# A change to a kernel

A Trainium2 kernel in raw Bass. Each change is traced through the code before it is run; then its result is given, and at the end why.

## The inputs

The reference program's inputs, by name, type and shape:

~~~text
x: float32 [16, 128, 256]
ctx_2048: float32 [16, 128, 256]
mask_BxSxS2_ff0: float32 [16, 128, 128]
g_xattn: float32 [4]
g_ffn: float32 [4]
L0_xattn_Wq: float32 [512, 256]
L0_xattn_Wk: float32 [256, 64]
L0_xattn_Wv: float32 [256, 64]
L0_xattn_Wsk: float32 [256, 64]
L0_xattn_Wsv: float32 [256, 64]
L0_xattn_Wo: float32 [256, 256]
L0_ffn_router_w: float32 [8, 256]
L0_ffn_w1: float32 [8, 256, 128]
L0_ffn_w2: float32 [8, 256, 128]
L0_ffn_w3: float32 [8, 128, 256]
L1_xattn_gamma: float32 []
L1_ffn_gate_w: float32 [8, 256]
L1_ffn_expert_w: float32 [8, 256, 256]
L1_ffn_expert_b: float32 [8, 256]
L2_xattn_wq: float32 [256, 256]
L2_xattn_bq: float32 [256]
L2_xattn_wk: float32 [256, 256]
L2_xattn_bk: float32 [256]
L2_xattn_wv: float32 [256, 256]
L2_xattn_bv: float32 [256]
L2_xattn_wo: float32 [256, 256]
L2_xattn_bo: float32 [256]
L2_ffn_factors: float32 [8, 256, 256]
L2_ffn_bias: float32 [256]
L3_ffn_w12: float32 [8, 256, 256]
L3_ffn_w3: float32 [8, 256, 128]
L3_ffn_router_w: float32 [8, 256]
L3_ffn_expert_bias: float32 [8]
L3_ffn_sw1: float32 [1024, 256]
L3_ffn_sw2: float32 [1024, 256]
L3_ffn_sw3: float32 [256, 1024]
~~~

## The kernel

This version passes the check below. Parts that the changes do not touch are left out, as marked.

~~~python
import numpy as np
from contextlib import ExitStack
import concourse.bass as bass
from concourse import mybir
F32 = mybir.dt.float32
BF16 = mybir.dt.bfloat16
F32R = mybir.dt.float32r
U32 = mybir.dt.uint32
I32 = mybir.dt.int32
ALU = mybir.AluOpType
ACT = mybir.ActivationFunctionType
AX = mybir.AxisListType
NB = 16
T = 128
C = 256
# ... lines 16 to 34 left out
TOP_E = 8
# ... lines 36 to 40 left out
    def __init__(self, sem, per, credit=0, base=0):
        self.sem, self.per, self.credit = sem, per, base + credit
        self.given = credit
    def at(self, item, k):
        return item * self.per + (k + self.credit)
def bass_program(nc, a, out, n_stages=8):
    ctx = ExitStack()
    with ctx:
# ... lines 49 to 55 left out
        def bank(n, k=1):
            return psum[:, 512 * n:512 * (n + k)]
        x = sb("x", [128, NB, C])
        ident = sb("ident", [128, 128])
        identb = sb("identb", [128, 128], BF16)
# ... lines 61 to 66 left out
        x_done = Flag(sem("x_done"), 1)
# ... lines 68 to 89 left out
        PT = sb("PT", [128, 12 * 512])
# ... lines 91 to 104 left out
        rden = sb("rden", [128, 512])
        bc_sb = sb("bc_sb", [128, 512])
# ... lines 107 to 110 left out
        arena = sb("arena", [128, 10240 + 3904])
        tail = arena[:, 10240:]
# ... lines 113 to 123 left out
        staging = PT[:, 0:4096]
# ... lines 125 to 127 left out
        half = sb("half", [128, 2, 9])
# ... lines 129 to 142 left out
        qop = ext0[0:120, 0:6144].rearrange("p (s h n) -> p s h n", s=3, h=8)
        xparts_at = here()
        xparts = sb("xparts", [128, 2, 3, C], BF16)
# ... lines 146 to 153 stand in the diff
        mxp2 = sb("mxp2", [128, 2, 3, 8], BF16)
        gg = sb("gg", [128, 1])
        cnat = sb("cnat", [128, 2, C])
# ... lines 157 to 174 left out
        q_tmp = sb("q_tmp", [128, C])
        qpad = sb("qpad", [128, 16, 32])
        qT4 = qT0[:].rearrange("p j b g q -> p (j b g q)").bitcast(F32).rearrange("p (s g t) -> p s g t", s=2, g=4)
        kT4 = k_parts[:].rearrange("p s c h r -> p (s c h r)").bitcast(F32).rearrange("p (s g t) -> p s g t", s=2, g=4)
        v4 = tail[:, 0:1024].rearrange("p (s h w) -> p s h w", s=2, h=16)
# ... lines 180 to 191 left out
        def over(at, name, shape, dt=F32):
# ... lines 193 to 320 left out
        def ff_flags(s):
# ... lines 322 to 327 left out
            if s == 3:
                names += [("route", 7, 0), ("tanh", 1, 0), ("mparts", 4, 0), ("mxT_psum", 1, 0), ("mxT", 1, 0), ("pv", 1, 0)]
# ... lines 330 to 339 left out
        count_psum, table_ready, zeroed = sem("count_psum"), sem("table_ready"), sem("zeroed")
# ... lines 341 to 349 left out
        combined7, summed7 = Flag(combined.sem, 1, 0, NB), Flag(summed.sem, 1, 0, NB)
        tile_flags = ["xT_psum", "xT", "xTl", "up", "silu", "uh", "qT_psum", "hh", "hl", "pvT", "pvc"]
        stage_flags(1, [(n, 1, 0) for n in tile_flags], N_TILES)
# ... lines 353 to 359 stand in the diff
        stage_flags(4, LN + [("ctx_loaded0", 16, 0), ("ctx_loaded1", 16, 0), ("msk_loaded0", 32, 0), ("msk_loaded1", 32, 0), ("msk", 2, 0), ("quant", 6, 0), ("xT_psum", 1, 0), ("xT", 1, 0), ("q_psum", 1, 0), ("k_psum", 1, 0),
                             ("qdve", 3, 0), ("k", 2, 0), ("qT_psum", 1, 0), ("qT", 1, 0), ("sq", 1, 0), ("mx", 2, 0), ("mparts", 4, 0),
                             ("mxT_psum", 1, 0), ("mxT", 1, 0), ("st", 1, 0), ("p", 2, 2), ("pv", 1, 0), ("pvc", 1, 0), ("pvT", 1, 0), ("rden", 1, 0), ("on", 1, 0),
                             ("oquant", 6, 0), ("oT_psum", 1, 0), ("oT", 1, 0), ("y", 1, 0), ("fin", 2, 0)])
# ... lines 364 to 367 left out
        class TileLoop:
            def __init__(self, st, base, names, weights, buffers):
# ... lines 370 to 372 left out
                self.wh, self.wl = weights
# ... lines 374 to 380 left out
        ends[0] = (x_done.sem, NB)
# ... lines 382 to 385 left out
        for n, s in enumerate((2, 4, 6)):
            ends[s] = (x_done.sem, NB * (n + 2))
# ... lines 388 to 391 left out
            for b in range(2):
                sp.dma_start(ctxT[:, b], a["ctxT"][:, b]).then_inc(f[0, f"ctx_loaded{b}"].sem, 16)
        def s0_sp(sp):
# ... lines 395 to 422 stand in the diff
            if t >= 2:
                dve.wait_ge(fr_xn.sem, fr_xn.at(t - 2, 1))
            nc.vector.bn_stats(stats[:, sl], x[:, t]).then_inc(fr_stats.sem, 1)
# ... lines 426 to 436 left out
        def front_apply(act, t):
# ... lines 438 to 441 left out
            nc.scalar.activation(xn1[:, t % 4], x[:, t], ACT.Identity, scale=rstd[:, sl], bias=nmr[:, t % 2]).then_inc(fr_xn.sem, 1)
        def front_transpose(pe, t):
# ... lines 444 to 448 left out
            for c in range(NC):
                o = nc.tensor.transpose(bank(0)[:, 256 + 128 * c:256 + 128 * (c + 1)], xn1[:, t % 4, 128 * c:128 * (c + 1)], ident[:])
            o.then_inc(fr_xT_psum.sem, 1)
        def front_copy(act, t):
            act.wait_ge(fr_xT_psum.sem, fr_xT_psum.at(t, 1))
            nc.scalar.copy(xnT1[:], bank(0)[:, 256:512].rearrange("p (c t) -> p c t", c=NC)).then_inc(fr_xT.sem, 1)
# ... lines 455 to 464 left out
        def front_tanh(act, q):
            act.wait_ge(route.sem, route.at(q, 3))
            nc.scalar.activation(th[:, :, 0:1], dl[:], ACT.Tanh, scale=0.5).then_inc(th_ready.sem, 1)
        def front_places(pe, q):
# ... lines 469 to 475 left out
            nc.tensor.matmul(o[:, 8:16], onesb[:], hot2[:, 2 * q], start=False, stop=True, skip_group_check=True).then_inc(place_psum.sem, 1)
        def front_route(dve, q, k, gate):
# ... lines 478 to 496 left out
            elif k == 4:
                o = V.tensor_tensor(hot, bc(iota8[:].unsqueeze(1).unsqueeze(1), both), bc(idf[:].unsqueeze(3), both), ALU.is_equal)
# ... lines 499 to 507 left out
            elif k == 7:
                dve.wait_ge(place_psum.sem, place_psum.at(q, 1))
                o = V.tensor_tensor(place[:], bank(0)[:, 272:288].rearrange("p (u e) -> p u e", u=2), bc(region0.unsqueeze(1), [128, 2, TOP_E]), ALU.add)
            elif k == 8:
                o = V.tensor_tensor(ohs[:], hot, bc(place[:].unsqueeze(2), both), ALU.mult)
# ... lines 513 to 516 left out
            elif k == 11:
                dve.wait_ge(th_ready.sem, th_ready.at(q, 1))
                o = V.tensor_scalar(wk_all[:, 2 * q:2 * q + 2, 0:1], th[:, :, 0:1], half[:, 1, gate:gate + 1], half[:, 0, gate:gate + 1], ALU.mult, ALU.add)
            elif k == 12:
                o = V.tensor_scalar(wk_all[:, 2 * q:2 * q + 2, 1:2], th[:, :, 0:1], half[:, 0, gate:gate + 1], half[:, 0, gate:gate + 1], ALU.mult, ALU.add)
# ... lines 522 to 528 stand in the diff
                                        in_=xn1[:, t % 4], in_offset=None).then_inc(scattered[t % 4], 16)
        def front_count(dve):
            q = NB // 2
            dve.wait_ge(place_psum.sem, place_psum.at(q - 1, 1))
            with nc.allow_low_precision(reason="counts of at most 16"):
                nc.vector.tensor_reduce(earlier[:], hot2[:].rearrange("p t e -> p e t"), axis=AX.X, op=ALU.add).then_inc(count_psum, 1)
        def front_count_pe(pe):
            pe.wait_ge(count_psum, 1)
            pe.wait_ge(route.sem, route.at(NB // 2 - 1, 8))
            nc.tensor.matmul(bank(0)[:, 304:312], onesb[:], earlier[:], start=True, stop=True, skip_group_check=True).then_inc(count_psum, 1)
        def front_table(dve, k, counts, base):
# ... lines 540 to 555 left out
            elif k == 5:
                o = V.tensor_tensor(tcmp[:, 0], bc(iota_t.unsqueeze(2), one), bc(upto[0:1].unsqueeze(1), one), ALU.is_ge)
            elif k == 6:
                o = V.tensor_tensor(tcmp[:, 1], tcmp[:, 0], bc(n_tiles[0:1, 2].unsqueeze(1), one), ALU.mult)
# ... lines 560 to 584 left out
        def unit_high(act, e):
            if e == 0:
                act.wait_ge(w_loaded[1], 16 * W13_PIECES)
            nc.scalar.copy(w1h[:, UNIT * e:UNIT * (e + 1)], arena[:, UNIT * e:UNIT * (e + 1)]).then_inc(w1_high, 1)
# ... lines 589 to 602 left out
        def weigh(act, t):
            act.wait_ge(gathered[t % 4], 32 * (t // 4 + 1))
            for k in range(2):
                nc.scalar.activation(got[:, t % 4, k], got[:, t % 4, k], ACT.Identity, scale=wk_all[:, t, k:k + 1]).then_inc(weighed.sem, 1)
# ... lines 607 to 651 left out
        def split3(V, eng, src, dst, res, fl, item, k0=0):
            if V is nc.gpsimd:
                plain(eng)
            V.tensor_copy(dst(0), src).then_inc(fl.sem, 1)
            eng.wait_ge(fl.sem, fl.at(item, k0 + 1))
            V.tensor_tensor(res, src, dst(0), ALU.subtract).then_inc(fl.sem, 1)
# ... lines 658 to 679 left out
        def s0_dve(dve):
            F = lambda n: f[0, n]
            V = nc.vector
            def wait(n, b, k):
                dve.wait_ge(F(n).sem, F(n).at(b, k))
# ... lines 685 to 689 left out
            def q_high(n, s):
                wait("qkv", n, 2)
                V.tensor_copy(qp(s, 0, 3), q_view(s).unsqueeze(2).to_broadcast([128, H0, 3, D0])).then_inc(F("qparts").sem, 1)
# ... lines 693 to 695 left out
            def q_low(n, s):
                wait("qparts", n, 2)
                V.tensor_copy(qp(s, 1, 2), rv.unsqueeze(2).to_broadcast([128, H0, 2, D0])).then_inc(F("qparts").sem, 1)
                wait("qparts", n, 3)
                V.tensor_tensor(qp(s, 5, 1).rearrange("p h o d -> p h (o d)"), rv, qp(s, 1, 1).rearrange("p h o d -> p h (o d)"), ALU.subtract).then_inc(F("qparts").sem, 1)
            def normalise(p):
                wait("pvT", p, 1)
                pv = bank(2).rearrange("p (m w) -> p m w", w=32)
                V.reciprocal(rden[:, 0:32].rearrange("p (m u) -> p m u", u=2), pv[:, :, 16:18]).then_inc(F("rden").sem, 1)
                wait("rden", p, 1)
                V.tensor_tensor(o_n[:].rearrange("p q h -> p (q h)").rearrange("p (m u d) -> p m u d", u=2, d=D0),
                                pv[:, :, 0:16].rearrange("p m (u d) -> p m u d", u=2),
                                rden[:, 0:32].rearrange("p (m u) -> p m u", u=2).unsqueeze(3).to_broadcast([128, 16, 2, D0]), ALU.mult).then_inc(F("on").sem, 1)
            def update(p):
                wait("y", p, 1)
                V.scalar_tensor_tensor(x[:, p], bank(2)[:, 0:C], gates[:, 0:1], x[:, p], ALU.mult, ALU.add).then_inc(x_done.sem, 1)
            def maxima(b, k):
# ... lines 713 to 715 left out
                src = bank(4, 2).rearrange("p (e c) -> p e c", e=2)[:, :, 0:m * w].rearrange("p e (j w) -> p e j w", w=w)
                V.tensor_reduce(mx0[:, u0:u0 + m].rearrange("p j e -> p e j"), src, axis=AX.X, op=ALU.max, negate=True).then_inc(F("mx").sem, 1)
            def split_maxima(b):
                wait("mx", b, 5)
                split3(V, dve, mx0[:].rearrange("p (q j) e -> p q e j", j=4), lambda r: mxp0[:, :, :, 4 * r:4 * r + 4],
                       mxr0[:].rearrange("p (q e j) -> p q e j", e=2, j=4), F("mparts"), b)
            def body(i, s, half_i):
# ... lines 723 to 783 left out
                if among(b):
                    wait("mxT_psum", b, 1)
                    V.tensor_copy(mxq0[:].rearrange("p b q -> p (b q)"), bank(4).bitcast(BF16)[:, 0:512]).then_inc(F("mxT").sem, 1)
# ... lines 787 to 789 left out
        def s0_act(act):
            F = lambda n: f[0, n]
            A = nc.scalar
            def wait(n, b, k):
                act.wait_ge(F(n).sem, F(n).at(b, k))
            def exponentials(p, r):
                wait("st", p, r + 1)
                A.activation(PT[:, 1024 * r:1024 * (r + 1)], bank(6, 2), ACT.Exp).then_inc(F("p").sem, 1)
            def copy_q(n, s, k):
                wait("qT_psum", n, k + 1)
                A.copy(qTs[s][:, 2 * k:2 * k + 2].rearrange("p j b g q -> p (j b g q)"), bank(2 - k).bitcast(BF16)).then_inc(F("qkT").sem, 1)
            def body(i, s, half_i):
# ... lines 802 to 805 left out
                if i == NB + 2:
                    act.wait_ge(x_done.sem, NB)
# ... lines 808 to 815 left out
                if among(pp):
                    wait("oT_psum", pp, 1)
                    A.copy(oT0[:], bank(2)[:, C:2 * C].rearrange("p (c t) -> p c t", c=NC)).then_inc(F("oT").sem, 1)
# ... lines 819 to 826 left out
                if among(m):
                    wait("xnT_psum", m, 1)
                    A.copy(xnT[:, s, :, 0:T], bank(0)[:, 0:C].rearrange("p (c t) -> p c t", c=NC)).then_inc(F("xnT").sem, 1)
                if among(n):
                    wait("kT_psum", n, 1)
                    A.copy(kTs[1 - s].rearrange("p j k -> p (j k)"), bank(1).bitcast(BF16)).then_inc(F("qkT").sem, 1)
                    copy_q(n, 1 - s, 0)
                if among(p):
                    wait("pv", p, 1)
                    A.copy(bc_sb[:].rearrange("p (g b q) -> p b g q", b=NQB, g=G0), bank(3).rearrange("p (b g q) -> p b g q", b=NQB, g=G0)).then_inc(F("pvc").sem, 1)
# ... lines 837 to 848 left out
            def wait(n, b, k):
                pe.wait_ge(F(n).sem, F(n).at(b, k))
# ... lines 851 to 948 left out
                    t.then_inc(F("pvT").sem, 1)
# ... lines 950 to 959 left out
                    t.then_inc(F("oT_psum").sem, 1)
# ... lines 961 to 994 left out
                    values(p, 1 - s, VALUE_TILES[2:6]).then_inc(F("pv").sem, 1)
# ... lines 996 to 1006 left out
        def s0_pool(pool):
# ... lines 1008 to 1010 left out
            def wait(n, b, k):
                pool.wait_ge(F(n).sem, F(n).at(b, k))
                plain(pool)
# ... lines 1014 to 1029 left out
            def place_values(b, s):
# ... lines 1031 to 1033 left out
                for k, (r0, c, blk, tiles) in enumerate(VALUE_ROWS):
                    if k:
                        wait("placed", b, k)
                    src = kv_f[32 * blk:32 * blk + 32, s, c, 64:128].rearrange("p (h d) -> p h d", d=D0)
# ... lines 1038 to 1065 left out
        def quant(dve, src, dst, sc, tmp, fl, item, k0, amax_done=False):
# ... lines 1067 to 1083 left out
        def s4_weight_quant(dve, i):
# ... lines 1085 to 1087 left out
            src, dst, tmp = wq_n[:, w, o], qw[:, w, o], qt_f[:]
# ... lines 1089 to 1170 left out
        def router_step(st, dve, p, s, k):
# ... lines 1172 to 1175 left out
            src = sel8 if st == 7 else lg
# ... lines 1177 to 1242 left out
        HALF = 4
# ... lines 1244 to 1423 left out
        def group_scatter(pool, gi, tiles=range(4), slots=()):
# ... lines 1425 to 1427 left out
            for u in tiles:
# ... lines 1429 to 1432 left out
                src = xnD[:, n, u % 2] if n < HALF else xnR[:, way_pos(n), u % 2]
# ... lines 1434 to 1440 left out
        def group_count_pe(pe):
            pe.wait_ge(count_psum, 3)
            pe.wait_ge(r7_lg.sem, r7_lg.at(3, 1))
            nc.tensor.matmul(bank(1)[:, 0:8], onesb[:], earlier[:], start=True, stop=True, skip_group_check=True).then_inc(count_psum, 1)
# ... lines 1445 to 1503 left out
        def s7_act(act):
            F = lambda n: f[7, n]
            def high(b, i):
                act.wait_ge(F("h").sem, F("h").at(b, i + 1))
                nc.scalar.copy(hTh[:, i % 4], hTf[:, i % 4]).then_inc(F("hh").sem, 1)
# ... lines 1509 to 1614 left out
        def tiles_sp(sp, L):
            def load(j):
                if j < N_TILES:
                    sl = j % 8
                    if j >= 8:
                        sp.wait_ge(L.t_psum.sem, L.t_psum.at(j - 8, 1))
                    row = sp.value_load(table[0:1, 0, j:j + 1], min_val=0, max_val=TOP_E * REGION + (TOP_E - 1) * T)
                    sp.dma_start(L.xt[:, sl], xs[bass.ds(row, T)]).then_inc(xt_in[sl], 16)
# ... lines 1623 to 1635 left out
        def tiles_pe(pe, L):
# ... lines 1637 to 1658 left out
            def transpose_h(j):
# ... lines 1660 to 1662 left out
                nc.tensor.transpose(bank(4 + j % 2)[:, 0:128], L.ht[:, j % 2], ident[:]).then_inc(L.h_psum.sem, 1)
# ... lines 1664 to 1703 left out
        def tiles_act(act, L):
            A = nc.scalar
            def high(j):
                if j < N_TILES:
                    act.wait_ge(L.t_psum.sem, L.t_psum.at(j, 1))
                    A.copy(L.xTh[:, j % 2], bank(j % 2)[:, 0:256].rearrange("p (c t) -> p c t", c=NC)).then_inc(L.t_high.sem, 1)
# ... lines 1710 to 1714 left out
            for j in range(N_TILES + 2):
# ... lines 1716 to 1718 left out
                if 0 <= j - 1 < N_TILES:
                    act.wait_ge(L.h_psum.sem, L.h_psum.at(j - 1, 1))
                    A.copy(L.hTh[:, (j - 1) % 2], bank(4 + (j - 1) % 2)[:, 0:128]).then_inc(L.h_high.sem, 1)
                high(j + 2)
                if 0 <= j - 2:
# ... lines 1724 to 1726 left out
                    A.copy(L.yt[:, (j - 2) % 3], bank(6 + (j - 2) % 2)[:, 0:C]).then_inc(L.d_out.sem, 1)
# ... lines 1728 to 1751 left out
                if L.st == 1 and n_stages > 4 and 10 <= j < 10 + 28:
                    s4_weight_quant(dve, j - 10)
        def s1_pool(pool, context, bias_split, bias_rows):
# ... lines 1755 to 1764 stand in the diff
                context(b, b % 2, b // 2)
            for k in range(3):
                pool.wait_ge(y_out[k], 16 * (N_TILES // 3))
# ... lines 1768 to 1770 left out
        def s3_pe(pe):
# ... lines 1772 to 1776 left out
            def body(p, b, n, s, turn, turn_b):
                pe.wait_ge(F("xnTl").sem, F("xnTl").at(b, 1))
                for j in range(4):
# ... lines 1780 to 1791 left out
                    if j == 2:
                        pe.wait_ge(F("mparts").sem, F("mparts").at(b, 4))
                        plain(pe)
                        for u in range(2):
                            t = nc.tensor.transpose(bank(6).bitcast(BF16)[0:72, T * u:T * (u + 1)], cwp[:, s, u].rearrange("p c e -> p (c e)"), identb[:])
                        t.then_inc(F("mxT_psum").sem, 1)
                    if j == 3:
                        pe.wait_ge(F("mxT").sem, F("mxT").at(b, 1))
# ... lines 1800 to 1802 left out
                        t.then_inc(F("pv").sem, 1)
# ... lines 1804 to 1809 left out
        def s3_act(act):
            def copy_weights(b):
                act.wait_ge(f[3, "mxT_psum"].sem, f[3, "mxT_psum"].at(b, 1))
                nc.scalar.copy(cpT[:], bank(6).bitcast(BF16)[0:72, 0:2 * T]).then_inc(f[3, "mxT"].sem, 1)
# ... lines 1814 to 1822 left out
            def first():
                for j in range(4):
                    if j == 1:
                        front(0, 0)
                    nc.scalar.copy(w3h[:, :, 512 * j:512 * (j + 1)], w3e[:, :, 512 * j:512 * (j + 1)]).then_inc(w3_high, 1)
            pipeline(act, first, body, lambda p, s: None, n_items=NB // 2)
        def s3_pool(pool):
# ... lines 1830 to 1832 left out
            def weight_parts(n, s):
# ... lines 1834 to 1837 left out
                P.tensor_copy(cwp[:, s, :, 0:3], bc(two.unsqueeze(2), [128, 2, 3, TOP_E])).then_inc(M.sem, 1)
# ... lines 1839 to 1843 left out
                P.tensor_copy(cwp[:, s, :, 3:6], bc(cwr[:].unsqueeze(2), [128, 2, 3, TOP_E])).then_inc(M.sem, 1)
                pool.wait_ge(M.sem, M.at(n, 3))
                plain(pool)
                P.tensor_tensor(cwp[:, s, :, 6:9], bc(cwr[:].unsqueeze(2), [128, 2, 3, TOP_E]), cwp[:, s, :, 3:6], ALU.subtract).then_inc(M.sem, 1)
# ... lines 1848 to 1863 left out
        def s3_dve(dve):
# ... lines 1865 to 1880 left out
            def body(b):
# ... lines 1882 to 1885 left out
                for j in range(4):
# ... lines 1887 to 1894 left out
                    if j == 3:
                        dve.wait_ge(F("pv").sem, F("pv").at(b, 1))
# ... lines 1897 to 1909 left out
                    elif n_stages > 4:
# ... lines 1911 to 1913 left out
                        if j == 1:
                            nc.vector.tensor_scalar(fb[:], fb[:], float(8.0 ** 0.5) / 128.0, None, ALU.mult)
                            nc.vector.tensor_copy(ident_r[:], ident[:]).then_inc(prep_w.sem, 1)
# ... lines 1917 to 1958 left out
        def inside(b):
            return 0 <= b < NB
        def s2_sp(sp):
            F = lambda n: f[2, n]
            def wait(n, b, k):
                sp.wait_ge(F(n).sem, F(n).at(b, k))
# ... lines 1965 to 1978 left out
            def body(i, s):
                n, sn = i + 3, 1 - s
                if not inside(n):
# ... lines 1982 to 2006 left out
        def s2_pool(pool):
            F = lambda n: f[2, n]
            P = nc.gpsimd
            rs = rstd_step(2, pool)
# ... lines 2011 to 2028 stand in the diff
                    if inside(n + 3):
                        gather(pool, n + 3)
                if n == 0:
                    gather(pool, 2)
                if inside(b):
# ... lines 2034 to 2036 left out
                if inside(n):
                    rs(n, 1 - s)
                    if n >= 2:
# ... lines 2040 to 2047 stand in the diff
        def s2_dve(dve):
            F = lambda n: f[2, n]
# ... lines 2050 to 2065 stand in the diff
                                axis=AX.X, op=ALU.max, negate=True).then_inc(F("mx").sem, 1)
            def body(i, s):
                pp, b, n = i - 2, i, i + 3
                if inside(b):
                    maxima(b, 0)
                    maxima(b, 1)
                if inside(n):
# ... lines 2073 to 2075 left out
                    dve.wait_ge(combined.sem, combined.at(n, 1))
                    ln_stats(2, dve, n, None, 1 - s)
                    if n < 2:
# ... lines 2079 to 2089 stand in the diff
                    split3(V, dve, mx2[:], lambda n: mxp2[:, :, n], mxr2[:], F("mparts"), b)
            if n_stages > 4:
                s4_weights_dve(dve)
            s2_turns(body)
        def s2_act(act):
            F = lambda n: f[2, n]
            def body(i, s):
                p, b = i - 1, i
                if inside(p):
                    for k in range(4):
                        for half in range(2):
                            act.wait_ge(F("st").sem, F("st").at(p, 2 * k + half + 1))
                            nc.scalar.activation(PT[:, 1024 * k + 512 * half:1024 * k + 512 * (half + 1)], bank(6 + half), ACT.Exp, scale=0.25).then_inc(F("p").sem, 1)
                        if k == 1 and inside(i + 5):
                            weigh(act, i + 5)
                elif inside(i + 5):
# ... lines 2106 to 2114 stand in the diff
            MM = nc.tensor.matmul
            def wait(n, b, k):
                pe.wait_ge(F(n).sem, F(n).at(b, k))
            def scores(b, k):
                if k < 2:
                    if b > 0:
                        wait("mx", b - 1, k + 3)
                else:
                    wait("mx", b, k - 1)
# ... lines 2124 to 2126 left out
                qt, h0 = k // 2, 4 * (k % 2)
                for h in range(4):
                    t = MM(bank(4 - 4 * (k % 2), 2)[:, 256 * h:256 * (h + 1)], qop[0:96, b % 3, h0 + h, 128 * qt:128 * (qt + 1)], kop[b % 3][0:96, h0 + h], start=True, stop=True)
                t.then_inc(F("sq").sem, 1)
            def key_scores(p, k):
                wait("mxT", p, 1 + k // 2)
                e, lt = k // 2, k % 2
                for m in range(4):
# ... lines 2135 to 2137 left out
                    t = MM(bank(6, 2)[:, 256 * m:256 * (m + 1)], kop[p % 3][:, h, 128 * lt:128 * (lt + 1)], qop[:, p % 3, h], start=True, stop=True)
                    if m % 2:
                        t.then_inc(F("st").sem, 1)
            def values(p, s, k):
# ... lines 2142 to 2165 stand in the diff
                if inside(b):
                    scores(b, 3)
# ... lines 2168 to 2182 stand in the diff
                if inside(n):
                    scores(n, 1)
            s2_turns(body)
        def s4_sp(sp):
            F = lambda n: f[4, n]
            def load(b, s):
                sp.dma_start(ctxT[:, s], a["ctxT"][:, b]).then_inc(F(f"ctx_loaded{s}").sem, 16)
                sp.dma_start(msk[:, s, 0], a["mask"][:, b]).then_inc(F(f"msk_loaded{s}").sem, 16)
                sp.dma_start(msk[:, s, 1], a["maskT"][:, b]).then_inc(F(f"msk_loaded{s}").sem, 16)
            load(0, 0)
            load(1, 1)
            with sp.Fori(0, NB // 2 - 1) as i:
                for u in range(2):
# ... lines 2196 to 2198 left out
                    load(i * 2 + (u + 2), u)
# ... lines 2200 to 2213 left out
        def s4_pool(pool):
# ... lines 2215 to 2226 left out
            def add_output(p):
# ... lines 2228 to 2231 left out
                P.tensor_tensor(x[:, p], x[:, p], y_tmp[:], ALU.add).then_inc(x_done.sem, 1)
# ... lines 2233 to 2268 left out
        def s4_dve(dve):
            F = lambda n: f[4, n]
            V = nc.vector
            def wait(n, b, k):
                dve.wait_ge(F(n).sem, F(n).at(b, k))
            def scale(b, s):
                wait("q_psum", b, 1)
                D = F("qdve")
                V.scalar_tensor_tensor(q_tmp[:], bank(1)[:, 0:C], qsc[:, s, 1:2], rows4[:, 3], ALU.mult, ALU.mult).then_inc(D.sem, 1)
                V.tensor_tensor(v4[:, s, :, 0:16], bank(1)[:, C:2 * C].rearrange("p (h d) -> p h d", d=16), rows4[:, 1].rearrange("p (h d) -> p h d", d=16), ALU.add).then_inc(D.sem, 1)
                dve.wait_ge(D.sem, D.at(b, 1))
                for e in range(2):
                    t = V.tensor_tensor(qpad[:].rearrange("p (g e r) w -> p g e r w", e=2, r=4)[:, :, e, :, 16 * e:16 * e + 16],
                                        q_tmp[:].rearrange("p (g e r d) -> p g e r d", g=2, e=2, r=4)[:, :, e],
                                        rows4[:, 0].rearrange("p (g e r d) -> p g e r d", g=2, e=2, r=4)[:, :, e], ALU.add)
                t.then_inc(D.sem, 1)
            def finish(p):
                wait("pvT", p, 1)
                pv = bank(3).rearrange("p (h w) -> p h w", w=32)
                V.reciprocal(rden[:, 0:16].unsqueeze(2), pv[:, :, 16:17]).then_inc(F("rden").sem, 1)
                wait("rden", p, 1)
                ov = o_n[:].rearrange("p q h -> p (q h)")
                V.tensor_tensor(ov.rearrange("p (g r d) -> p r g d", r=4, d=16), pv.rearrange("p (r g) w -> p r g w", r=4)[:, :, :, 0:16],
                                rden[:, 0:16].rearrange("p (r g) -> p r g", r=4).unsqueeze(3).to_broadcast([128, 4, 4, 16]), ALU.mult).then_inc(F("on").sem, 1)
                wait("on", p, 1)
                quant(dve, ov, qo[:], osc[:], qt_f[:], F("oquant"), p, 0)
            def output_scale(p):
                wait("y", p, 1)
                if not isinstance(p, int) or p > 0:
                    dve.wait_ge(x_done.sem, p + 2 * NB)
# ... lines 2299 to 2302 left out
            def body(pp, p, b, n, m, s, turn):
# ... lines 2304 to 2308 left out
                for k in range(2):
                    V.tensor_reduce(mx4[:, 8 * k:8 * k + 8], bank(4 + 2 * k, 2).rearrange("p (h l) -> p h l", h=8), axis=AX.X, op=ALU.max, negate=True).then_inc(F("mx").sem, 1)
                wait("mx", b, 2)
# ... lines 2312 to 2316 left out
                if isinstance(b, int) and b == NB - 1 and n_stages > 5:
                    for k in range(2):
                        ff_apply(5, dve, k, k)
                    dve.wait_ge(x_done.sem, 2 * NB + 8)
# ... lines 2321 to 2324 left out
                if isinstance(b, int) and b == NB - 2 and n_stages > 5:
                    dve.wait_ge(x_done.sem, 2 * NB + 4)
# ... lines 2327 to 2330 left out
            def last():
# ... lines 2332 to 2337 left out
                V.tensor_tensor(x[:, NB - 1], x[:, NB - 1], y_tmp[:], ALU.add).then_inc(x_done.sem, 1)
            turns(dve, first, body, last)
        def s4_act(act):
            F = lambda n: f[4, n]
            A = nc.scalar
            def wait(n, b, k):
                act.wait_ge(F(n).sem, F(n).at(b, k))
            def copy_x(b):
                wait("xT_psum", b, 1)
                A.copy(qxT[:], bank(0).bitcast(BF16)[:, 0:256].rearrange("p (c t) -> p c t", c=2)).then_inc(F("xT").sem, 1)
# ... lines 2348 to 2351 left out
            def copy_q(b, s):
                wait("qT_psum", b, 1)
                A.copy(qT4[:, s], bank(0).rearrange("p (g t) -> p g t", g=4)).then_inc(F("qT").sem, 1)
            def copy_o(p):
                wait("oT_psum", p, 1)
                A.copy(qoT[:], bank(3).bitcast(BF16)[:, 512:768].rearrange("p (c t) -> p c t", c=2)).then_inc(F("oT").sem, 1)
            def copy_values(p):
                wait("pv", p, 1)
                A.copy(bc_sb[:], bank(3)).then_inc(F("pvc").sem, 1)
            def copy_maxima(b):
                wait("mxT_psum", b, 1)
                A.copy(mxq4[0:48, :], bank(0).bitcast(BF16)[0:48, 0:128]).then_inc(F("mxT").sem, 1)
# ... lines 2364 to 2367 left out
            def body(pp, p, b, n, m, s, turn):
# ... lines 2369 to 2379 left out
                for k in range(2):
                    A.activation(PT[:, 1024 * k:1024 * (k + 1)], bank(4 + 2 * k, 2), ACT.Exp).then_inc(F("p").sem, 1)
# ... lines 2382 to 2388 left out
        def s4_pe(pe):
            F = lambda n: f[4, n]
            MM = nc.tensor.matmul
            def wait(n, b, k):
                pe.wait_ge(F(n).sem, F(n).at(b, k))
# ... lines 2394 to 2422 left out
            def values(p, s):
# ... lines 2424 to 2432 left out
                t.then_inc(F("pv").sem, 1)
            def transpose_values(p):
                wait("pvc", p, 1)
                plain(pe)
                for r in range(4):
                    t = nc.tensor.transpose(bank(3)[:, 128 * r:128 * (r + 1)], bc_sb[:, 128 * r:128 * (r + 1)], ident[:])
                t.then_inc(F("pvT").sem, 1)
            def transpose_o(p):
# ... lines 2441 to 2443 left out
                t.then_inc(F("oT_psum").sem, 1)
# ... lines 2445 to 2456 left out
            def body(pp, p, b, n, m, s, turn):
# ... lines 2458 to 2480 left out
                for k in range(2):
                    wait("mx", b, k + 1)
# ... lines 2483 to 2485 left out
                nc.tensor.transpose(bank(0).bitcast(BF16)[0:48, 0:128], mxp4[:].rearrange("p r h -> p (r h)"), identb[:]).then_inc(F("mxT_psum").sem, 1)
                if p is not None:
                    transpose_values(p)
                wait("mxT", b, 1)
# ... lines 2490 to 2514 left out
        def s6_sp(sp):
            F = lambda n: f[6, n]
            def load(b):
                sp.dma_start(ctxT[:, b % 2], a["ctxT"][:, b]).then_inc(F(f"ctx_loaded{b % 2}").sem, 16)
# ... lines 2519 to 2540 left out
        def s6_dve(dve):
# ... lines 2542 to 2549 left out
            for b in range(NB):
# ... lines 2551 to 2561 left out
                nc.vector.scalar_tensor_tensor(x[:, b], bank(4 + b % 2)[:, 0:C], gates[:, 3:4], x[:, b], ALU.mult, ALU.add).then_inc(x_done.sem, 1)
                if n_stages > 7 and b == NB - 3:
                    dve.wait_ge(x_done.sem, 3 * NB + 2)
                    pair_stats(dve, 0)
        def s6_act(act):
            F = lambda n: f[6, n]
            for b in range(NB):
                act.wait_ge(F("s_psum").sem, F("s_psum").at(b, 1))
                nc.scalar.activation(sgm[:, b % 2], bank(2 + b % 2).rearrange("p (n m) -> p n m", n=2), ACT.Sigmoid, scale=float(T) ** -0.5).then_inc(F("s").sem, 1)
                act.wait_ge(raw_in(b).sem, raw_in(b).at(b // 4, 16))
                nc.scalar.copy(w7h[:, b * W7C:(b + 1) * W7C], w7_raw[b % 4]).then_inc(F("w7_high").sem, 1)
        def s6_pe(pe):
# ... lines 2574 to 2582 left out
            for b in range(NB):
# ... lines 2584 to 2589 left out
                pe.wait_ge(x_done.sem, b + (3 * NB - 1))
# ... lines 2591 to 2658 left out
        def _(act):
# ... lines 2660 to 2667 left out
            for s in range(2):
                A.copy(q_parts[:, s, :, 48:64], q_const[:].rearrange("p (h r) -> p h r", h=H0))
                A.copy(k_parts[:, s, :, :, 48:64], k_const[:].rearrange("p (c h r) -> p c h r", c=2, h=HK0)).then_inc(gates_ready, 1)
# ... lines 2671 to 2683 left out
        def _(dve):
# ... lines 2685 to 2708 left out
            V.tensor_tensor(gg[:], gates[:, 1:2], gates[:, 8:9], ALU.mult).then_inc(G.sem, 1)
# ... lines 2710 to 2779 left out
        def _(pe):
# ... lines 2781 to 2784 left out
            for s, prog in enumerate((None, lambda: tiles_pe(pe, L1), lambda: (s4_weights_pe(pe) if n_stages > 4 else None, s2_pe(pe)), lambda: s3_pe(pe), lambda: s4_pe(pe),
                                      lambda: s5_pe(pe), lambda: s6_pe(pe), lambda: s7_pe(pe))):
                if 0 < s < n_stages:
# ... lines 2788 to 2791 left out
                    if s in (1, 3):
                        pe.wait_ge(w_loaded[1], 16 * W13_PIECES)
# ... lines 2794 to 2801 left out
                    if s == 7:
                        pe.wait_ge(f[6, "w7_low"].sem, NB)
                    prog()
# ... lines 2805 to 2811 stand in the diff
        return ((u + 0x7FFF + ((u >> 16) & 1)) >> 16).astype(np.uint16)
    def back(bits):
        return (bits.astype(np.uint32) << 16).view(np.float32)
# ... lines 2815 to 2819 left out
    d["ident"] = np.eye(128, dtype=np.float32)
# ... lines 2821 to 2908 left out
~~~

## The check

Each version is built for the chip and then run in the instruction-level simulator with its race detector on. The run must end, and the outputs must be finite and agree with the reference within bounds. A version can fail by a data race, a semaphore race, a deadlock, NaN or inf, wrong values, a read of memory that it has not written, or a refusal by the build. The simulator fills memory that was never written with NaN and refuses most reads of bytes that still belong to an earlier tile. The race detector takes semaphore waits and drains, with what follows from them, as order. Queue order serves between TensorE's matmuls and transposes, except in the row-tile case below; on another engine it does not order a compute instruction's write after an earlier compute instruction's read, whatever the distance. It also counts as data races, when nothing orders them, two engines on one PSUM bank and 32-partition quadrant, reads included; two matmuls from different row tiles of one tiling mode into one bank and quadrant; and two Pool instructions in which different Q7 cores both read or both write the same 16 partitions, the cores being counted from each operand's start partition. A wait on an engine's compute instruction covers its earlier compute instructions. Most reads of SBUF or PSUM bytes last written under another tensor's name are refused, padding included.

## Change 1, to the kernel above

~~~diff
--- before.py
+++ after.py
@@ -146,8 +146,7 @@
         xres = sb("xres", [128, C])
         v_raw_at = here()
         v_raw = sb("v_raw", [128, 2, 2 * 128])
-        v2 = tail[:, 0:768].rearrange("p (s l m w) -> p s l m w", s=2, l=2, m=4)
-        ones2 = tail[:, 768:816]
+        v2 = tail[:, 0:576].rearrange("p (s n) -> p s n", s=2)[:, :, 0:272].rearrange("p s (l m w) -> p s l m w", l=2, m=4)
         v2_ready = sem("v2_ready")
         mx2 = sb("mx2", [128, 2, 8])
         mxr2 = sb("mxr2", [128, 2, 8])
@@ -353,7 +352,7 @@
         tile_flags7 = ["xT_psum", "xT", "qT_psum", "q_psum", "k_psum", "pvc", "pvT", "mxT_psum", "oT", "oT_psum", "on"]
         stage_flags(2, LN + [("parts", 4, 0), ("q_stored0", 16, 0), ("q_stored1", 16, 0), ("v_loaded0", 16, 0), ("v_loaded1", 16, 0), ("v", 1, 0),
                              ("sq", 4, 0), ("mx", 4, 0), ("mparts", 4, 0), ("mxT_psum", 1, 0), ("mxT", 2, 0), ("st", 8, 0), ("p", 8, 0),
-                             ("pv", 1, 0), ("rden", 1, 0), ("on", 1, 0)])
+                             ("pv", 1, 0), ("pvc", 1, 0), ("pvT", 1, 0), ("rden", 1, 0), ("on", 1, 0), ("oT_psum", 1, 0)])
         sel2_in = sem("sel2_in")
         k_in2, q_in2 = ([sem(f"{n}_in2_{u}") for u in range(3)] for n in "kq")
         ff_flags(3)
@@ -395,28 +394,38 @@
             F = lambda n: f[0, n]
             def load(b, s):
                 sp.dma_start(ctxT[:, s], a["ctxT"][:, b]).then_inc(F(f"ctx_loaded{s}").sem, 16)
-            def clear(q):
-                if q > 0:
-                    sp.wait_ge(zeroed, 16 * q)
+            def clear(q, half):
+                if q > 0 or half > 0:
+                    sp.wait_ge(zeroed, 32 * q + 16 * half)
                 else:
                     sp.wait_ge(zero_ready, 2)
+                e = TOP_E // 2
                 if q < NB:
                     rows = xs[0:TOP_E * REGION].rearrange("(e q p) d -> q p e d", e=TOP_E, p=T)[q]
                 else:
                     rows = xs[TOP_E * REGION:].rearrange("(e p) d -> p e d", p=T)
-                sp.dma_start(rows, qpad[:, 0:8].rearrange("p h w -> p (h w)").unsqueeze(1).to_broadcast([T, TOP_E, C])).then_inc(zeroed, 16)
+                sp.dma_start(rows[:, e * half:e * (half + 1)], qpad[:, 0:8].rearrange("p h w -> p (h w)").unsqueeze(1).to_broadcast([T, e, C])).then_inc(zeroed, 16)
             def weights(k):
                 m = 10240 // W13_PIECES
                 sp.dma_start(arena[:, m * k:m * (k + 1)], a["w13"][:, m * k:m * (k + 1)]).then_inc(w_loaded[1], 16)
-            for n in range(NB - 2):
+            def behind(b, k):
+                sp.wait_ge(F("mx").sem, F("mx").at(b, k))
+            for n in range(NB):
                 sp.wait_ge(F("qkv_psum").sem, F("qkv_psum").at(n, 1))
-                load(n + 2, n % 2)
+                if n < NB - 2:
+                    load(n + 2, n % 2)
                 if n >= 1:
-                    clear(n - 1)
-                if n % 3 == 2:
-                    weights(n // 3)
-            for q in range(NB - 3, NB + 1):
-                clear(q)
+                    clear(n - 1, 0)
+                    behind(n - 1, 2)
+                    weights(n - 1)
+                    behind(n - 1, 4)
+                    clear(n - 1, 1)
+            clear(NB - 1, 0)
+            behind(NB - 1, 2)
+            weights(NB - 1)
+            clear(NB - 1, 1)
+            clear(NB, 0)
+            clear(NB, 1)
         def front_stats(dve, t):
             sl = 2 + t % 2
             dve.wait_ge(x_done.sem, t + 1)
@@ -522,7 +531,7 @@
             o.then_inc(route.sem, 1)
         def front_scatter(pool, t):
             pool.wait_ge(route.sem, route.at(t // 2, 11))
-            pool.wait_ge(zeroed, 16 * (t + 1 if t < NB - 1 else NB + 1))
+            pool.wait_ge(zeroed, 32 * (t + 1 if t < NB - 1 else NB + 1))
             plain(pool)
             for k in range(2):
                 pool.indirect_dma_start(out=xs[:], out_offset=bass.IndirectOffsetOnAxis(ap=rows_u[:, t, k:k + 1], axis=0),
@@ -1755,10 +1764,9 @@
             P = nc.gpsimd
             pool.wait_ge(loaded_later, LOADS_1)
             bias_split()
-            P.memset(tail[:, 0:816], 0.0).then_inc(v2_ready, 1)
+            P.memset(tail[:, 0:576], 0.0).then_inc(v2_ready, 1)
             pool.wait_ge(v2_ready, 1)
-            P.memset(ones2[:, 0:16], 1.0)
-            P.memset(ones2[:, 32:48], 1.0).then_inc(v2_ready, 1)
+            P.memset(v2[:, :, :, :, 16:34:17], 1.0).then_inc(v2_ready, 1)
             for b in range(NB):
                 if b == 4:
                     bias_rows()
@@ -2011,18 +2019,15 @@
             def wait(n, b, k):
                 pool.wait_ge(F(n).sem, F(n).at(b, k))
                 plain(pool)
-            def add(p):
-                wait("on", p, 1)
-                P.tensor_tensor(x[:, p], x[:, p], q_tmp[:], ALU.add).then_inc(x_done.sem, 1)
             def lay(b, s):
                 wait(f"v_loaded{s}", b // 2, 16)
                 if b >= 2:
                     wait("pv", b - 2, 1)
                 raw = v_raw[:, s].rearrange("p (l m e d) -> p l m e d", l=2, e=2, d=16)
                 P.tensor_copy(v2[:, s, :, :, 0:16], raw[:, :, :, 0])
-                P.tensor_copy(v2[:, s, :, :, 32:48], raw[:, :, :, 1]).then_inc(F("v").sem, 1)
+                P.tensor_copy(v2[:, s, :, :, 17:33], raw[:, :, :, 1]).then_inc(F("v").sem, 1)
             def body(i, s):
-                pp, b, n = i - 2, i, i + 3
+                b, n = i, i + 3
                 def fetch_rows():
                     if 2 <= n + 1 < NB:
                         sum_rows(pool, n + 1)
@@ -2040,8 +2045,6 @@
                         normalise(P, pool, n, 1 - s)
                     else:
                         fetch_rows()
-                if inside(pp):
-                    add(pp)
                 if inside(n) and n >= 2:
                     operands(P, pool, n, 1 - s)
             s2_turns(body)
@@ -2050,16 +2053,19 @@
             V = nc.vector
             def wait(n, b, k):
                 dve.wait_ge(F(n).sem, F(n).at(b, k))
-            def reciprocals(p, s):
-                wait("pv", p, 1)
-                if p > 0:
-                    wait("on", p - 1, 1)
-                V.reciprocal(bc_sb[:, 0:C], bank(2 + s)[:, C:2 * C]).then_inc(F("rden").sem, 1)
-            def scale(p, s):
+            def normalise_values(p):
+                wait("pvT", p, 1)
+                pv = bank(3).rearrange("p (n w) -> p n w", w=32)
+                V.reciprocal(rden[:, 0:16].unsqueeze(2), pv[:, :, 16:17]).then_inc(F("rden").sem, 1)
                 wait("rden", p, 1)
-                if p > 0:
-                    dve.wait_ge(x_done.sem, NB + p)
-                V.scalar_tensor_tensor(q_tmp[:], bank(2 + s)[:, 0:C], gg[:], bc_sb[:, 0:C], ALU.mult, ALU.mult).then_inc(F("on").sem, 1)
+                for qt in range(2):
+                    t = V.tensor_tensor(q_tmp[:, 128 * qt:128 * (qt + 1)].rearrange("p (m e d) -> p e m d", m=4, e=2),
+                                        pv[:, 8 * qt:8 * qt + 8, 0:16].rearrange("p (e m) d -> p e m d", e=2),
+                                        rden[:, 8 * qt:8 * qt + 8].rearrange("p (e m) -> p e m", e=2).unsqueeze(3).to_broadcast([128, 2, 4, 16]), ALU.mult)
+                t.then_inc(F("on").sem, 1)
+            def update(p):
+                wait("oT_psum", p, 1)
+                V.scalar_tensor_tensor(x[:, p], bank(3)[:, 0:C], gg[:], x[:, p], ALU.mult, ALU.add).then_inc(x_done.sem, 1)
             def maxima(b, k):
                 wait("sq", b, k + 1)
                 V.tensor_reduce(mx2[:, k // 2, 4 * (k % 2):4 * (k % 2) + 4], bank(4 - 4 * (k % 2), 2).rearrange("p (h l) -> p h l", h=4),
@@ -2079,11 +2085,11 @@
                         normalise(V, dve, n, 1 - s)
                         operands(V, dve, n, 1 - s)
                 if inside(pp):
-                    reciprocals(pp, s)
+                    normalise_values(pp)
                 if inside(b):
                     maxima(b, 2)
                 if inside(pp):
-                    scale(pp, s)
+                    update(pp)
                 if inside(b):
                     maxima(b, 3)
                     wait("mx", b, 4)
@@ -2106,9 +2112,14 @@
                     weigh(act, i + 5)
                 if inside(b):
                     act.wait_ge(F("mxT_psum").sem, F("mxT_psum").at(b, 1))
-                    src = bank(2 + s).bitcast(BF16)[0:24, 0:256].unsqueeze(1).to_broadcast([24, 4, C])
+                    src = bank(3).bitcast(BF16)[0:24, 0:256].unsqueeze(1).to_broadcast([24, 4, C])
                     for e in range(2):
                         nc.scalar.copy(qop[96:120, b % 3].rearrange("p (m e) n -> p m e n", e=2)[:, :, e], src).then_inc(F("mxT").sem, 1)
+                if inside(p):
+                    act.wait_ge(F("pv").sem, F("pv").at(p, 1))
+                    if p > 0:
+                        act.wait_ge(F("pvT").sem, F("pvT").at(p - 1, 1))
+                    nc.scalar.copy(bc_sb[:].rearrange("p (t e q) -> p e t q", t=2, e=2), bank(2).rearrange("p (e t q) -> p e t q", e=2, t=2)).then_inc(F("pvc").sem, 1)
             s2_turns(body)
         def s2_pe(pe):
             F = lambda n: f[2, n]
@@ -2142,24 +2153,36 @@
                 e, lt = k // 2, k % 2
                 if k == 0:
                     wait("v", p, 1)
-                    wait("mxT", p, 2)
-                    if p >= 2:
-                        wait("on", p - 2, 1)
+                    if p > 0:
+                        wait("pvc", p - 1, 1)
                 wait("p", p, 2 * k + 2)
-                for what in range(2):
-                    for m in range(4):
-                        g = (v2[:, s, lt, m] if what == 0 else ones2)[:, 16 * e:16 * e + 32]
-                        t = MM(bank(2 + s)[32 * m:32 * (m + 1), C * what:C * (what + 1)], g, PT[:, 1024 * k + 256 * m:1024 * k + 256 * (m + 1)],
-                               start=(k == 0 and what == 0), stop=(k == 3), skip_group_check=True)
+                for m in range(4):
+                    at = 288 * s + 34 * (4 * lt + m) + 17 * e
+                    t = MM(bank(2)[32 * m:32 * (m + 1), C * e:C * (e + 1)], tail[:, at:at + 32], PT[:, 1024 * k + 256 * m:1024 * k + 256 * (m + 1)],
+                           start=(k == 0), stop=(k == 3), skip_group_check=True)
                 return t
+            def transpose_values(p):
+                wait("pvc", p, 1)
+                if p > 0:
+                    pe.wait_ge(x_done.sem, NB + p)
+                for r in range(4):
+                    t = nc.tensor.transpose(bank(3)[:, 128 * r:128 * (r + 1)], bc_sb[:, 128 * r:128 * (r + 1)], ident[:])
+                t.then_inc(F("pvT").sem, 1)
+            def transpose_back(p):
+                wait("on", p, 1)
+                for qt in range(2):
+                    t = nc.tensor.transpose(bank(3)[:, 128 * qt:128 * (qt + 1)], q_tmp[:, 128 * qt:128 * (qt + 1)], ident[:])
+                t.then_inc(F("oT_psum").sem, 1)
             pe.wait_ge(v2_ready, 2)
             pe.wait_ge(sel2_in, 48)
             def body(i, s):
-                p, b, n = i - 1, i, i + 1
+                pp, p, b, n = i - 2, i - 1, i, i + 1
                 if inside(p):
                     key_scores(p, 0)
                 if inside(b):
                     scores(b, 2)
+                if inside(pp):
+                    transpose_values(pp)
                 if inside(p):
                     key_scores(p, 1)
                     values(p, 1 - s, 0)
@@ -2168,15 +2191,20 @@
                 if inside(p):
                     key_scores(p, 2)
                     values(p, 1 - s, 1)
+                if inside(pp):
+                    transpose_back(pp)
+                if inside(p):
                     key_scores(p, 3)
                     values(p, 1 - s, 2)
                 if inside(n):
                     scores(n, 0)
                 if inside(b):
                     wait("mparts", b, 4)
+                    if inside(pp):
+                        pe.wait_ge(x_done.sem, NB + pp + 1)
                     plain(pe)
                     for qt in range(2):
-                        t = nc.tensor.transpose(bank(2 + s).bitcast(BF16)[0:24, 128 * qt:128 * (qt + 1)], mxp2[:, qt].rearrange("p r h -> p (r h)"), identb[:])
+                        t = nc.tensor.transpose(bank(3).bitcast(BF16)[0:24, 128 * qt:128 * (qt + 1)], mxp2[:, qt].rearrange("p r h -> p (r h)"), identb[:])
                     t.then_inc(F("mxT_psum").sem, 1)
                 if inside(p):
                     values(p, 1 - s, 3).then_inc(F("pv").sem, 1)
@@ -2805,7 +2833,7 @@
 LOADS_0 = 16 * (2 + 2 + 4)
 LOADS_1 = 16 * 4
 LOADS_R = 16 * 4
-W13_PIECES = 4
+W13_PIECES = 16
 def layouts(inp):
     def bf16(v):
         u = np.ascontiguousarray(v, np.float32).view(np.uint32).astype(np.uint64)
~~~

### Trace

1. The diff, hunk by hunk.
   - `v2` moves to `tail[:, 0:576]`: two slots of 288 columns, 272 used, blocks of width 34. `ones2` goes.
   - Stage 2 gains flags `pvc`, `pvT`, `oT_psum`.
   - `s0_sp`: `clear` is halved (`zeroed` rises 32 per q), and `weights` comes in 16 pieces behind `mx`.
   - `front_scatter` waits for 32 per region.
   - `s1_pool`: new memsets of zeros and ones.
   - `s2_pool`: `add` goes, and `lay` writes columns 17:33.
   - `s2_dve`: `normalise_values` and `update` work on bank 3, `rden`, `q_tmp`, `x`.
   - `s2_act`: the mxT source becomes bank 3, and bank 2 is copied to `bc_sb`.
   - `s2_pe`: values go to bank 2; `transpose_values`, `transpose_back` and the mxT transposes go to bank 3.
   - `W13_PIECES` becomes 16.

2. `v2` geometry. The window starts at `288 * s + 34 * (4 * lt + m) + 17 * e`, width 32. For e=0 it holds 16 values, a one at 16, then 15 values of the other head. For e=1 it starts at 17: values 17..32, a one at 33 (window index 16), then the next block. The last window is 288+238+17=543 to 575, inside 576. Slot 0 ends at 287, inside its own slot. Columns 272..287 come from `P.memset(tail[:, 0:576], 0.0)`, so nothing there is unwritten.

3. The ones. `16:34:17` picks 16 and 33. Over m (step 34) and l (step 136 = 8·17) this is one run of 16 elements at step 17, twice by slot. Is the order kept? Pool waits `v2_ready` 1 between the memsets, and PE waits 2. `lay` writes 0:16 and 17:33 only, so the ones survive. Its slot reuse waits `pv` of b-2.

4. Accumulation in bank 2. Trips k=0..3 have (e, lt) = (0,0), (0,1), (1,0), (1,1), and only k=0 has `start`. The Trainium skill's PSUM page says the start clears the bits of the whole bank on the written quadrant, so k=2 at columns 256:512 finds clear bits and overwrites, and k=3 adds. Each m has its own quadrant and its own k=0 start. Does the missing `stop` on columns 0:256 matter? The same page says the last flag has no effect, and `skip_group_check=True` is set. All 128 partitions are written, since M=32 for each of four m.

5. Layout chain. ACT puts bank 2 column 256e+128t+q at `bc_sb` column 256t+128e+q. Transpose r=2t+e gives n=4r+m=8t+4e+m in `pv`. Denominators are at w=16, giving 16 reciprocals. The product reads `8 * qt:8 * qt + 8` as (e m) and writes `q_tmp` at 32m+16e+d. The old output row was 32m+16e+d as well. `transpose_back` puts query q of tile qt at column 128qt+q. `update` adds gg times that to `x[:, p]`, the same formula. Only one PSUM tensor input occurs per DVE instruction.

6. Bank 2 order. `values(p, ., 0)` waits `pvc` of p-1, so ACT has read. ACT waits `pv` of p, attached to k=3. Closed.

7. Bank 3 order, trip i=5 (pp=3, p=4, b=5). PE writes `transpose_values(3)` after the mxT of item 4. `key_scores(4, 0)` waits only for the first of two ACT copies; can the second still be reading? ACT in trip 4 issues both mxT(4) copies and then the `pvc` copy of item 3. PE waits `pvc` of 3, and a wait on an engine's compute instruction covers its earlier compute instructions. Closed.
   The previous DVE read, `update(2)`, is covered by `x_done` NB+3. `transpose_back(3)` waits `on`, which follows both products. The mxT(5) transposes wait `x_done` NB+4, which is `update(3)`.
   In trip 1 no pp exists. The mxT(1) write follows `key_scores(0, 2)`, which waits `mxT` 2 of item 0. In trip 2, `pvc` of 0 follows the mxT(1) copies. In trip 17, `pvc` of 15 comes from trip 16.

8. SBUF reuse. `bc_sb` for p is written after `pvT` of p-1, so PE has read. `q_tmp` and `rden` for p are written after `update(p-1)` waited `oT_psum` of p-1, which follows `on` of p-1. RAW on `rden` has its own wait. `x[:, p]` moved from Pool to DVE; Pool's earlier reads of it feed operands, scores and values, which lead to `pvT`, on which DVE waited. DVE's writes to `x` in `combine` are behind `combined`, waited for by DVE in trip p-3.

9. Cycle check, trip i. DVE runs: maxima 0 and 1, `normalise_values` (needs `pvT`), maxima 2, `update` (needs `oT_psum`), maxima 3, parts. PE runs: scores(b,2), `transpose_values`, key scores 1, values 0, scores(b,3), values 1, `transpose_back`, then scores(n,0) needing `mx` 3, then mparts. `transpose_back` needs `on` and the exponentials of p. ACT runs: exponentials, mxT copies, then `pvc` of p needing `pv`, which PE gives after the mxT transposes. Its `pvT` wait is for p-1=pp, issued earlier in this trip. No cycle.

10. Stage end. 16 increments of `x_done` still reach 2·NB. The last now comes from DVE after `transpose_back(15)`, which follows ACT's last copy and, through operands and `lay`, Pool's data. Other engines' work is covered.

11. `zeroed`. clear(0,0) waits `zero_ready` and gives 16; clear(0,1) waits 16 and gives 32; clear(14,1) gives 480; clear(16,1) gives 34·16=544. The scatter waits 32(t+1), at the last 32·17=544. Each DMA waits for the previous, so no two share the count in flight. Slices 0:4 and 4:8 cover all eight, with matching broadcast `[T, e, C]`.

12. `weights`. Piece width is 640; k runs 0..14 in the loop and 15 after, 256 in all, which both printed waits express through `W13_PIECES`. Does the `mx` wait block SP before a needed load? At trip n, load(n+2) goes out first, then `mx` of n-1. The later roles `n` and `m` run ahead of the maxima item; how far is in left-out lines, as is the place of `unit_high(0)`, which must not precede ACT's work for the last maxima. The x_done wait at i == NB+2 in `s0_act` suggests such work comes late, but this is not shown.

13. `plain(pe)` is missing before the new fp32 transposes, though stage 4 has it. Its body is left out; `front_count_pe` issues a matmul after two waits without it, so nothing printed makes it mandatory. The flag names `pvc`, `pvT`, `oT_psum` go through `stage_flags`, like those beside them.

14. Weighing: no printed line yields a fault. The riskiest new access is `transpose_values` overwriting bank 3 while ACT's second mxT copy may read; `wait("pvc", p, 1)` closes it, since that copy precedes on ACT. What remains is the unseen placement of `unit_high` and `plain`. The forecast is that the version passes.

Verdict before the run: it passes the check (chance of passing: 77 in 100).

### Result

The version passed the check. It also gave the right result on a Trainium2 chip.

## Why change 1 passed

A near version failed with a data race:

~~~text
RaceCondition: Single-core race (core 0)
READ(arena) without proper synchronization with prior op WRITE(arena) which is Pool instruction #589, but this READ is only synchronized with Pool instructions through #579.
Prior Instruction I-10151 :  PL TensorCopy out=[dt.float32@arena_set+10512:[[14144, 128], [34, 8], [1, 16]]] in=[dt.float32@v_raw_set+256:[[512, 128], [32, 8], [1, 16]]] 
Current Instruction I-17588 :  PE Matmult out=[dt.float32@psum_set+394496:[[4096, 32], [1, 256]]] in=[dt.float32@PT_set+3840:[[6144, 128], [1, 256]], dt.float32@arena_set+10495:[[14144, 128], [1, 32]]] start_tensor_calc=False stop_tensor_calc=True tile_size=(128, 32) tile_position=(0, 96)  update:S[pv]++1
~~~

From that version to this one (the hunks that bear on the fault; 4 others are left out):

~~~diff
--- before.py
+++ after.py
@@ -147,5 +147,5 @@
         v_raw_at = here()
         v_raw = sb("v_raw", [128, 2, 2 * 128])
-        v2 = tail[:, 0:544].rearrange("p (s l m w) -> p s l m w", s=2, l=2, m=4)
+        v2 = tail[:, 0:576].rearrange("p (s n) -> p s n", s=2)[:, :, 0:272].rearrange("p s (l m w) -> p s l m w", l=2, m=4)
         v2_ready = sem("v2_ready")
         mx2 = sb("mx2", [128, 2, 8])
@@ -1755,5 +1765,5 @@
             pool.wait_ge(loaded_later, LOADS_1)
             bias_split()
-            P.memset(tail[:, 0:560], 0.0).then_inc(v2_ready, 1)
+            P.memset(tail[:, 0:576], 0.0).then_inc(v2_ready, 1)
             pool.wait_ge(v2_ready, 1)
             P.memset(v2[:, :, :, :, 16:34:17], 1.0).then_inc(v2_ready, 1)
@@ -2148,5 +2158,5 @@
                 wait("p", p, 2 * k + 2)
                 for m in range(4):
-                    at = 34 * (4 * (2 * s + lt) + m) + 17 * e
+                    at = 288 * s + 34 * (4 * lt + m) + 17 * e
                     t = MM(bank(2)[32 * m:32 * (m + 1), C * e:C * (e + 1)], tail[:, at:at + 32], PT[:, 1024 * k + 256 * m:1024 * k + 256 * (m + 1)],
                            start=(k == 0), stop=(k == 3), skip_group_check=True)
~~~

The easiest place to break was the edge between the two value slots. Each matmul reads 32 columns, but a head needs only 17, so the last window of a slot runs past its final block. That window (`lt`=1, `m`=3, `e`=1) starts at 238 + 17 = 255 and covers 255 to 286.

In the near version slot 1 began at column 272. The message shows this: PE reads from `arena_set+10495` = 10240 + 255, while Pool instruction #589 writes from `arena_set+10512` = 10240 + 272. The two share columns 272 to 286. `lay` waits on PE only through `pv` of `b - 2`, and PE waits on `lay` only through `v` of its own item. So the next item's `lay` into slot 1 was unordered with this read, and PE was synchronized only through Pool #579.

Here `at = 288 * s + 34 * (4 * lt + m) + 17 * e` and the 288-column slots leave columns 272 to 287 as padding. `P.memset(tail[:, 0:576], 0.0)` writes them once, and PE waits for it through `v2_ready`. Slot 1 now ends its last window at 288 + 286 = 574.

The overlapping columns fed only output rows that no result uses: they are copied and transposed with the rest, but `pv` is used at 0:17 of each 32. The deciding rule is the message's: a read that no wait or drain, with what follows from them, orders after another engine's write to the same bytes is a race, whether or not the value is used.

The trace in hindsight. Step 2 decided it: "Slot 0 ends at 287, inside its own slot", taken as the end of the window 255 to 286, with columns 272 to 287 covered by the memset. It checked containment without saying which race containment prevents, and step 14 ranked bank 3 as riskier than the slot edge that really raced in the near version. Step 12 rested on the left-out place of `unit_high`, and step 13 on the left-out body of `plain`; step 8 relied on left-out lines for the order of the `x` writes in `combine`. The pass settles these for the checker, and the chip run returned the right result.

To carry over. When operand windows are made wider than the data they need and packed into rotating slots, compute the last window of each slot and check that it ends before the next slot's first written column, and that the padding it reads has been written.
